# A change to a kernel

A Trainium2 kernel in raw Bass. Each change is traced through the code before it is run; then its result is given, and at the end why.

## The inputs

From the reference program:

~~~python
kernel_name = 'mk_gnn_resnorm_d2_gnn_r16_b51d02'
~~~

The reference program's inputs, by name, type and shape:

~~~text
x: float32 [6250, 32]
src: int32 [106250]
dst: int32 [106250]
edge_attr_3: float32 [106250, 3]
edge_weight: float32 [106250]
edge_weight1: float32 [106250, 1]
L0_gnn_Wl: float32 [3, 32, 256]
L0_gnn_bl: float32 [3, 256]
L0_gnn_Wr: float32 [3, 32, 256]
L0_gnn_br: float32 [3, 256]
L0_gnn_att: float32 [3, 8, 32]
L0_gnn_conv_bias: float32 [3, 32]
L0_gnn_bn_gamma: float32 [3, 32]
L0_gnn_bn_beta: float32 [3, 32]
L1_gnn_w1: float32 [1, 64]
L1_gnn_b1: float32 [64]
L1_gnn_w2: float32 [64, 384]
L1_gnn_b2: float32 [384]
~~~

## The kernel

This version passes the check below. Parts that the changes do not touch are left out, as marked.

~~~python
# ... lines 1 to 3 stand in the diff
import numpy as np
from concourse import mybir
P = 128
N, C, H, LAYERS, E = 6250, 32, 8, 3, 106250
BLOCKS = -(-N // P)
NB = 4 * -(-BLOCKS // 4)
PAIR = 2 * P
PAIRS = -(-E // PAIR)
ROWS = PAIRS + 1
S6 = 6
BODIES = 8
GS = S6 * BODIES
NBODIES = 2 * -(-(PAIRS + BLOCKS - 1) // (2 * S6))
GROUPS = -(-NBODIES // BODIES)
LASTB = NBODIES - (GROUPS - 1) * BODIES
NS = NBODIES * S6
NSP = -(-NS // P) * P
KQ = NSP // P
J = 3
CH = 16
CW = J * PAIR
C1 = C + 1
HC = H * C
AGG = H * C1 + H
ZW = HC + H
# ... lines 29 to 32 left out
SELF = NB // 2
ZS = SELF + NS
QS = NS // J + SELF
AGGS = NS + GROUPS + 1
NUMBERS = NS + 2
LAG = 3
AHEAD = 8
WIDE = 8 + 8 * 5
ALU = mybir.AluOpType
ACT = mybir.ActivationFunctionType
AX = mybir.AxisListType
# ... lines 44 to 49 stand in the diff
    with ctx:
        def sb(name, shape, dt=F32):
            return ctx.enter_context(nc.sbuf_tensor(name, shape, dt))
        def sem(name):
            return ctx.enter_context(nc.semaphore(name))
# ... lines 55 to 61 left out
        w_rows = dram("w_rows", (1, NSP * PAIR))
        v_edges = dram("v_edges", (P, NSP * 2 * 3))
        xn = sb("xn", [P, NB, C])
        hn = sb("hn", [P, NB, C])
# ... lines 66 to 72 stand in the diff
        ident = sb("ident", [P, P])
        iota_f = sb("iota_f", [P, P])
# ... lines 75 to 82 left out
        atts = sb("atts", [P, LAYERS, HC])
# ... lines 84 to 90 left out
        xs = sb("xs", [P, 2, GS, 2, C1])
        dr = sb("dr", [P, S6, PAIR], BF16)
# ... lines 93 to 101 stand in the diff
        pg = sb("pg", [P, J * 2, CH, H])
        mg = sb("mg", [P, J * 2, CH, H])
        fl = sb("fl", [P, 3 * CW + 1], BF16)
# ... lines 105 to 121 left out
        xp = sb("xp", [P, 2, 2, HC])
# ... lines 123 to 126 left out
        psum = ctx.enter_context(nc.psum_tensor("psum", [P, 8, 512], F32))
        def z_ps(r, lo=0, hi=ZW):
            return psum[:, 2 * r:2 * r + 2, lo:hi]
# ... lines 130 to 178 left out
        bsum2 = in_xs([LAYERS * ZW])
        bhb = in_xs([LAYERS * ZW], BF16)
        srow = in_acc([KQ, PAIR], I32)
# ... lines 182 to 188 stand in the diff
        lastr = px[:].rearrange("p a b c -> p (a b c)")[:, 0:KQ * PAIR].rearrange("p (q e) -> p q e", q=KQ)
# ... lines 190 to 199 left out
        tq = in_l1([3, 6, 24])
# ... lines 201 to 213 stand in the diff
        s_set = sem("s_set")
# ... lines 215 to 225 left out
        gat = [sem(f"gat{s}") for s in range(S6)]
        drl = [sem(f"drl{h}") for h in range(2)]
        front_done = sem("front_done")
        xt_done = sem("xt_done")
        xs_done = sem("xs_done")
        z_done = sem("z_done")
# ... lines 232 to 238 stand in the diff
        px_done = sem("px_done")
        pm_done = sem("pm_done")
        agg_done = sem("agg_done")
        acc_done = sem("acc_done")
# ... lines 243 to 267 left out
        gb_done = sem("gb_done")
# ... lines 269 to 271 left out
        h_done = sem("h_done")
# ... lines 273 to 296 left out
        abs1_done = sem("abs1_done")
# ... lines 298 to 303 stand in the diff
        flat_d = dlocs.rearrange("o (q p e) -> p (o q) e", q=KQ, p=P)
# ... lines 305 to 307 left out
        def _(sp):
            sp.dma_start(dsti, dst.rearrange("r e -> (r e)").rearrange("(p e) -> p e", p=P)).then_inc(s_in, 16)
            sp.dma_start(xn[:, 0:BLOCKS, :], x).then_inc(s_in, 16)
            for k in range(3):
                sp.dma_start(wz[32 * k:32 * k + 32, :, 0:HC], Wr.rearrange("l c k -> c l k")).then_inc(s_wt, 16)
            sp.dma_start(wz[96:128, :, 0:HC], Wl.rearrange("l c k -> c l k")).then_inc(s_wt, 16)
            sp.dma_start(watt, att.rearrange("l h c -> (l h c)").partition_broadcast(P)).then_inc(s_wt, 16)
            sp.dma_start(bsum.rearrange("p (l z) -> p l z", l=LAYERS)[:, :, 0:HC], bl.partition_broadcast(P)).then_inc(s_wt, 16)
            sp.dma_start(bsum2.rearrange("p (l z) -> p l z", l=LAYERS)[0:96, :, 0:HC], br.partition_broadcast(96)).then_inc(s_wt, 16)
# ... lines 317 to 347 left out
            def load_places(l, g, i):
                for half in range(2):
                    n = steps_of(l, g, i, 3 * half)
                    k0 = (g * BODIES + i) * S6 + 3 * half
# ... lines 352 to 376 left out
            with sp.Fori(0, NS // S6) as i:
                for half in range(2):
                    k0 = i * S6 + 3 * half
# ... lines 380 to 386 left out
        def _(pool):
# ... lines 388 to 410 left out
            def attention_body(l, i, starts):
                k0 = i * 2 * S6
                for s in range(2 * S6):
# ... lines 414 to 416 left out
                    for t in range(2):
# ... lines 418 to 421 left out
                        if t == 0 and (s >= LAG or not starts):
                            to = rowsets[:, bass.ds((k0 + (2 * GS + s - LAG)) % (2 * GS), 1), :, 0:C].rearrange("p o q c -> p (o q) c") \
# ... lines 424 to 508 left out
        def _(pe):
# ... lines 510 to 517 left out
            pe.matmul(psum[0:1, 3, 0:NSP], rd[:, 0:1], mask, start=True, stop=True).then_inc(s_pe, 1)
            pe.wait_ge(s_set, FIELDS)
            pe.wait_ge(s_rows2, 16 * 2 * KQ)
            for r in range(2 * KQ):
# ... lines 522 to 526 left out
                for f in range(3):
                    last = pe.transpose(psum[:, 5 + 2 * (r % 2), f * P:f * P + P],
                                        vrow.rearrange("p q (e f) -> p q e f", f=3)[:, q, e, f], ident[:])
                last.then_inc(s_tr, 1)
            pe.sem_inc(front_done, AHEAD)
            pe.sem_inc(z_done, AHEAD)
# ... lines 533 to 551 stand in the diff
                              start=True, stop=False)
# ... lines 553 to 588 stand in the diff
                pe.wait_ge(c_ends, q + 1)
                pe.matmul(psum[0:H, 6, 0:4 * CH], sel_h[:], ends[:].rearrange("p a c -> p (a c)"),
# ... lines 591 to 594 left out
                pe.matmul(psum[:, 7, 0:2 * CH], sel_ht[:], carry[:, :, 0:CH], start=True, stop=True).then_inc(c_bk, 1)
# ... lines 596 to 598 left out
                for j in range(J):
                    for k in range(2):
                        last = pe.transpose(tp_ps(j)[:, k * P:(k + 1) * P], run_f[:, (2 * j + k) * P:(2 * j + k + 1) * P], ident[:])
                    last.then_inc(c_tp, 1)
                if more:
                    early_fronts(l, g + 1, (2,))
# ... lines 605 to 614 stand in the diff
                for e in range(2):
                    last = pe.transpose(xt_ps(r)[:, e * P:(e + 1) * P], xw[:, r, e, :], ident[:])
                last.then_inc(front_done, 1)
            def transposed_sums(l, m, r):
                pe.wait_ge(gb_done, AHEAD + l * SELF + m + 1)
                pe.wait_ge(at_done, AHEAD + l * SELF + m - 1)
                for e in range(2):
                    for j in range(2):
                        last = pe.transpose(psum[:, 2 * r, e * HC + j * P:e * HC + (j + 1) * P], gb[:, r, e, j * P:(j + 1) * P], ident[:])
                last.then_inc(gt_done, 1)
            def layer_output(l, m, r):
                pe.wait_ge(at_done, AHEAD + l * SELF + m + 1)
                pe.wait_ge(h_done, AHEAD + l * SELF + m - 1)
                for e in range(2):
                    for j in range(2):
                        last = pe.matmul(psum[:, 4 + r, e * C:(e + 1) * C], at[:, r, e * HC + j * P:e * HC + (j + 1) * P],
                                         wn[:, bass.ds(l, 1), j, :].rearrange("p o c -> p (o c)"),
                                         start=(j == 0), stop=(j == 1))
                last.then_inc(o_done, 1)
            with pe.Fori(0, LAYERS) as l:
# ... lines 635 to 641 stand in the diff
                    pe_group(l, g, True, True)
                pe_maxima(l, GROUPS - 2, True)
                pe_group(l, GROUPS - 1, True, True, LASTB)
                for i in range(LASTB, BODIES):
                    pe_body(l, GROUPS - 1, i, False, True, True)
                pe_maxima(l, GROUPS - 1, False)
                pe_group(l, GROUPS, False, True, LASTB)
                for r in range(2):
# ... lines 650 to 660 stand in the diff
                        transposed_sums(l, i * 2 + r + 1, 1 - r)
                        layer_output(l, i * 2 + r, r)
                transposed_sums(l, SELF - 1, 1)
                layer_output(l, SELF - 2, 0)
                layer_output(l, SELF - 1, 1)
                for k in range(2):
                    pe.wait_ge(n_sum, 2 * l + k + 1)
                    pe.matmul(psum[:, 6 + k, 0:C], ones[:], hsum[:, k, :], start=True, stop=True).then_inc(n_all, 1)
# ... lines 669 to 671 left out
            def radial(k, r):
# ... lines 673 to 675 left out
                for e in range(2):
                    rows = hid[:, r, e * P:(e + 1) * P]
                    last = pe.matmul(psum[:, 2 * r + e, 0:HC + P], rows, w2e[:], start=True, stop=True)
                last.then_inc(rr_done, 1)
            def sum_messages(k, s, batch):
# ... lines 681 to 691 left out
                for e in range(2):
                    last = pe.matmul(parts[:, :, 8], oh[:, r, e, :], msg[:, s // 3, 2 * (s % 3) + e, 0:C], start=(e == 0), stop=(e == 1))
# ... lines 694 to 711 left out
        def _(act):
            op = nc.scalar
            act.sem_inc(xt_done, AHEAD)
            act.sem_inc(lin_done, AHEAD)
            act.sem_inc(pm_done, AHEAD)
            act.sem_inc(abs_done, AHEAD)
            act.sem_inc(relu_done, AHEAD)
# ... lines 719 to 763 stand in the diff
                for i in range(n, n + more_b):
                    act_body(l, g, i, False, b, False, i == n + more_b - 1)
# ... lines 766 to 773 stand in the diff
                    act.wait_ge(c_sub, q * J + j + 1)
                    op.activation(pg[:, 2 * j:2 * j + 2], lg[:, 2 * j:2 * j + 2], ACT.Exp).then_inc(c_pg, 1)
                act.wait_ge(c_mg, (q + 1) * J)
            def self_rows(l, m, r):
                act.wait_ge(front_done, AHEAD + l * ZS + NS + m - 1)
                pair = bass.ds(m * 2, 2) if not isinstance(m, int) else slice(m * 2, m * 2 + 2)
                op.copy(xw[:, r, :, 0:C], xn[:, pair, :])
                op.copy(xw[:, r, :, 96:128], xn[:, pair, :]).then_inc(xw_done, 1)
            def self_keep(l, m, r):
                act.wait_ge(front_done, AHEAD + l * ZS + NS + m + 1)
                act.wait_ge(z_done, AHEAD + l * ZS + NS + m - 1)
# ... lines 785 to 792 stand in the diff
                    act_group(l, g, True, True)
                act_maxima(l, GROUPS - 2, True)
                act_group(l, GROUPS - 1, True, True, LASTB, BODIES - LASTB)
# ... lines 796 to 799 left out
                with act.Fori(0, SELF // 2 - 1) as i:
                    for r in range(2):
                        self_keep(l, i * 2 + r, r)
# ... lines 803 to 813 stand in the diff
                    for r in range(2):
                        m = l * SELF + i * 2 + r
                        act.wait_ge(gt_done, AHEAD + m + 1)
                        act.wait_ge(o_done, AHEAD + m - 1)
                        op.copy(at[:, r, 0:2 * HC], psum[:, 2 * r, 0:2 * HC]).then_inc(at_done, 1)
                act.wait_ge(n_var, l + 1)
                op.activation(hsum[:, 2, :], hsum[:, 2, :], ACT.Sqrt).then_inc(n_sqrt, 1)
            for counter in (hid_done, oh1_done, abs1_done, fq_done):
                act.sem_inc(counter, AHEAD)
# ... lines 823 to 831 left out
            def one_hot1(k, r):
                act.wait_ge(ag1_done, AHEAD + k - 1)
                act.wait_ge(oh1_done, AHEAD + k)
                for e in range(2):
                    last = op.activation(dist[:, e, :], iota_f[:], ACT.Abs, bias=ndloc[:, bass.ds(k, 1), e])
# ... lines 837 to 867 left out
        def _(v):
# ... lines 869 to 872 left out
            op.memset(ones[:], 1.0)
# ... lines 874 to 879 stand in the diff
            op.tensor_scalar(ident[:], iota_f[:], iota_p[:, 0:1], None, ALU.is_equal)
# ... lines 881 to 921 left out
            op.tensor_copy(rd[:, 1:2], psum[0:BLOCKS - 1, 1, 1:2])
            seq(op.tensor_copy(col, psum[0:BLOCKS - 1, 1, 0:2]))
            seq(op.tensor_scalar(mask, iota_k[0:BLOCKS - 1], col[:, 0:1], None, ALU.is_ge))
# ... lines 925 to 931 stand in the diff
            seq(op.tensor_copy(tci, tcol))
# ... lines 933 to 1006 left out
            op.memset(slope[:, 2:3], 1.0)
# ... lines 1008 to 1111 stand in the diff
                v.wait_ge(fl_done, 16 * q + 16)
                op.tensor_scalar(ends[:, 2, :], mask_c[:], open_f[:, CW - 1:CW], None, ALU.mult)
# ... lines 1114 to 1117 left out
            def maxima(l, g, more):
# ... lines 1119 to 1135 left out
                op.tensor_scalar(fhot[:], iota_f[0:H, :], first[:, bass.ds(g, 1)], None, ALU.is_equal)
                v.wait_ge(c_bk, q + 1)
                seq(op.tensor_tensor(back[:], psum[:, 7, 0:2 * CH].rearrange("p (a c) -> p a c", a=2),
# ... lines 1139 to 1145 stand in the diff
                seq(op.tensor_tensor(fix[:, 1:2], carried[0:H, 0:1], run_f[0:H, 0:1], ALU.subtract))
# ... lines 1147 to 1150 left out
                for j in range(J):
                    v.wait_ge(c_tp, q * J + j + 1)
# ... lines 1153 to 1158 left out
                for j in range(J):
                    lasts = laste[:, bass.ds(g * GS, GS), :].rearrange("p (c j) e -> p j e c", j=J)[:, j]
                    op.tensor_tensor(mg[:, 2 * j:2 * j + 2], tp_ps(j).rearrange("p (e c h) -> p e c h", e=2, c=CH),
                                     lasts.unsqueeze(3).to_broadcast([P, 2, CH, H]), ALU.mult).then_inc(c_mg, 1)
# ... lines 1163 to 1183 left out
            def residuals(l, i):
                v.wait_ge(o_done, AHEAD + l * SELF + i * 2 + 2)
                here = hn[:, bass.ds(i * 4, 4), :] if not isinstance(i, int) else hn[:, i * 4:i * 4 + 4, :]
                rows = xn[:, bass.ds(i * 4, 4), :] if not isinstance(i, int) else xn[:, i * 4:i * 4 + 4, :]
# ... lines 1188 to 1191 left out
            with v.Fori(0, LAYERS) as l:
# ... lines 1193 to 1208 left out
                dve_group(l, GROUPS - 1, True, True, LASTB)
                running(l, GROUPS - 1)
                maxima(l, GROUPS - 1, False)
# ... lines 1212 to 1224 stand in the diff
                seq(op.tensor_scalar(g0, den, 0.0, -BIG, ALU.is_equal, ALU.mult))
# ... lines 1226 to 1322 left out
            for counter in (pa_done, pr_done, pb_done, dm_done, dt_done, t_done, q_done, rp_done, msg_done, ad_done):
                v.sem_inc(counter, HELD)
            v.sem_inc(l1_go, 1)
            def prepare(i, half, batch):
                for s in range(3 * half, 3 * half + 3):
                    v.wait_ge(gat[s], 32 * LAYERS * NBODIES + 32 * i + 32)
                f5 = feat[:, 3 * half:3 * half + 3].rearrange("p s e f -> p (s e) f")[:, :, 16:56].rearrange("p n (i v) -> p n i v", i=5)
                unit5 = unit[:, bass.ds(i * S6 + 3 * half, 3)].rearrange("p s e i -> p (s e) i")
                v.wait_ge(dt_done, HELD + batch)
                op.tensor_tensor(tq[:, 0].rearrange("p n (i v) -> p n i v", i=3), f5[:, :, 0:3],
                                 unit5[:, :, 0:3].unsqueeze(3).to_broadcast([P, 6, 3, 8]), ALU.mult).then_inc(dm_done, 1)
            def scalar_product(i, half, batch):
                v.wait_ge(pa_done, HELD + i * S6 + 3 * half - 3)
                v.wait_ge(dm_done, HELD + batch + 1)
# ... lines 1337 to 1346 stand in the diff
                op.tensor_tensor(pa[:, r].rearrange("p e (u t) -> p e u t", t=16),
                                 z_ps(r, 0, 256).rearrange("p e (u t) -> p e u t", t=16),
                                 feat[:, s, :, 0:16].unsqueeze(2).to_broadcast([P, 2, 16, 16]), ALU.mult).then_inc(pa_done, 1)
                if summed is not None:
                    add_messages(summed, b)
                v.wait_ge(q_done, HELD + batch + 1)
                v.wait_ge(fq_done, AHEAD + batch + 1)
                v.wait_ge(ag1_done, AHEAD + k + 1 - S6)
                op.tensor_tensor(
                    pb[:, s].rearrange("p e i (u t) -> p e i u t", t=16),
                    z_ps(r, HC, HC + P).rearrange("p e (u t) -> p e u t", t=16).unsqueeze(2).to_broadcast([P, 2, 3, 8, 16]),
                    gq[:, half, n:n + 2].unsqueeze(3).to_broadcast([P, 2, 3, 8, 16]), ALU.mult).then_inc(pb_done, 1)
                if following is not None:
                    prepare(*following)
                v.wait_ge(pa_done, HELD + k + 1)
                if s % 3 == 0:
                    v.wait_ge(ag1_done, AHEAD + k - 3)
                op.tensor_reduce(msg[:, half, n:n + 2, 24:40], pa[:, r].rearrange("p e (u t) -> p e u t", t=16), AX.X, ALU.add).then_inc(pr_done, 1)
                if following is not None:
                    scalar_product(*following)
                if adds is not None:
                    sum_inputs(adds, (s + 3) % S6)
# ... lines 1369 to 1374 left out
            def sum_inputs(k, s):
                v.wait_ge(ag1_done, AHEAD + k + 1)
                v.wait_ge(ad_done, HELD + k)
                op.tensor_reduce(rp, sums_ps(s % 2), AX.X, ALU.add).then_inc(rp_done, 1)
            def add_messages(k, b):
                v.wait_ge(rp_done, HELD + k + 1)
                sums = acc1[:, bass.ds(b, 1), :].rearrange("p o c -> p (o c)")
                op.tensor_tensor(sums, sums, rp, ALU.add).then_inc(ad_done, 1)
            def two_batches(i, starts):
# ... lines 1384 to 1394 stand in the diff
            for s in range(3):
                products(s, s, 0, following=(0, 1, 1) if s == 2 else None)
            messages(0, 0, 0)
            two_batches(0, True)
# ... lines 1399 to 1410 stand in the diff
                                 acc1[:, :, 0:24].rearrange("p b (i u) -> p b i u", i=3), ALU.add))
# ... lines 1412 to 1437 left out
~~~

## The check

Each version is built for the chip and then run in the instruction-level simulator with its race detector on. The run must end, and the outputs must be finite and agree with the reference within bounds. A version can fail by a data race, a semaphore race, a deadlock, NaN or inf, wrong values, a read of memory that it has not written, or a refusal by the build. The simulator fills memory that was never written with NaN and refuses most reads of bytes that still belong to an earlier tile.

## Change 1, to the kernel above

~~~diff
--- before.py
+++ after.py
@@ -1,3 +1,4 @@
+import itertools
 from contextlib import ExitStack
 from math import pi, sqrt
 import concourse.bass as bass
@@ -44,6 +45,8 @@
 F32, BF16, I32 = mybir.dt.float32, mybir.dt.bfloat16, mybir.dt.int32
 def steps_of(l, g, i, s):
     return l * NS + (g * BODIES + i) * S6 + s
+def pin(engine, count):
+    return count if isinstance(count, int) else engine.snap(count)
 def gatv2_program(nc, x, src, dst, edge_w, edge_v, Wl, bl, Wr, br, att, conv_bias, gamma, beta,
                   w1, b1, w2, b2, out):
     ctx = ExitStack()
@@ -66,7 +69,7 @@
         x3 = sb("x3", [P, NB, 3 * C], BF16)
         acc = sb("acc", [P, NB, AGG])
         self_l = sb("self_l", [P, NB, H])
-        brow = sb("brow", [1, NSP], I32)
+        brow = sb("brow", [1, (NBODIES + 2) * 8], I32)
         srci = sb("srci", [P, NSP, 2], I32)
         ndloc = sb("ndloc", [P, NSP, 2])
         laste = sb("laste", [P, NSP, 2])
@@ -93,9 +96,8 @@
         oht = sb("oht", [P, S6, PAIR], BF16)
         xt = sb("xt", [P, 2, PAIR])
         dist = sb("dist", [P, 2, P])
-        u = sb("u", [P, 2, 2, HC])
-        lr = sb("lr", [P, 2, J, 2, H])
-        lin = sb("lin", [P, 2, J, 2, H])
+        u = sb("u", [P, 2, 2, H, C1])
+        u_flat = u[:].rearrange("p a b h c -> p (a b h c)")[:, 0:4 * HC]
         oh = sb("oh", [P, 3, 2, P])
         px = sb("px", [P, 3, 2, AGG])
         lg = sb("lg", [P, J * 2, CH, H])
@@ -182,7 +184,7 @@
         drow = in_acc([KQ, PAIR], I32)
         dl = in_xs([KQ, PAIR])
         srcf = in_xs([KQ, PAIR])
-        key = u[:].rearrange("p a b c -> p (a b) c")
+        key = u_flat.rearrange("p (q e) -> p q e", q=KQ)
         kw = gate[:].rearrange("p a b c -> p (a b c)")[:, 0:KQ * (PAIR + 2)].rearrange("p (q e) -> p q e", q=KQ)
         dlb = gate[:].rearrange("p a b c -> p (a b c)")[:, KQ * (PAIR + 2):KQ * (PAIR + 2 + P)].bitcast(BF16).rearrange("p (q e) -> p q e", q=KQ)
         valid = gb[:].rearrange("p a b c -> p (a b c)")[:, 0:KQ * PAIR].rearrange("p (q e) -> p q e", q=KQ)
@@ -201,13 +203,13 @@
         gq = in_l1([2, 6, 3, 16])
         msg = in_l1([2, 6, C + 8])
         stat = in_l1([4, NB])
-        pa = u[:]
+        pa = u_flat.rearrange("p (r e c) -> p r e c", r=2, e=2)
         hid = xt
         w2e = sb("w2e", [P, 384])
         pb = xs[:].rearrange("p a b c d -> p (a b c d)")[:, 0:S6 * 768].rearrange("p (a e i x) -> p a e i x", a=S6, e=2, i=3)
         w2raw = xs[:].rearrange("p a b c d -> p (a b c d)")[0:65, 2048:2048 + 384]
         w1c = sb("w1c", [64, 2])
-        kwins = [t[:].rearrange("p a b c -> p (a b c)")[:, 0:CW + 2] for t in (xp, u)]
+        kwins = [xp[:].rearrange("p a b c -> p (a b c)")[:, 0:CW + 2], u_flat[:, 0:CW + 2]]
         s_in = sem("s_in")
         s_wt = sem("s_wt")
         s_iota = sem("s_iota")
@@ -232,7 +234,6 @@
         u_done = sem("u_done")
         r_done = sem("r_done")
         lin_done = sem("lin_done")
-        l_done = sem("l_done")
         oht_done = sem("oht_done")
         abs_done = sem("abs_done")
         relu_done = sem("relu_done")
@@ -298,6 +299,11 @@
         ag1_done = sem("ag1_done")
         passed = sem("passed")
         s_out = sem("s_out")
+        names = itertools.count()
+        def blocks_from(engine, t, j, n):
+            regs = [engine.alloc_register(f"block{next(names)}") for _ in range(n)]
+            engine.load(regs, brow[0:1, t * 8 + j:t * 8 + j + n] if isinstance(t, int) else brow[0:1, bass.ds(t * 8 + j, n)])
+            return [engine.snap(r, donate=True, min_val=0, max_val=BLOCKS - 1) for r in regs]
         block = ctx.enter_context(nc.Block())
         flat_w = w_rows.rearrange("o (q p e) -> p (o q) e", q=KQ, p=P)
         flat_k = keys[:, 1:1 + NSP * PAIR].rearrange("o (q p e) -> p (o q) e", q=KQ, p=P)
@@ -533,19 +539,20 @@
             pe.sem_inc(agg_done, AHEAD)
             pe.sem_inc(gt_done, AHEAD)
             pe.sem_inc(o_done, AHEAD)
-            def front(l, k, s, t):
+            def front(zk, mk, s, gathered, b):
                 r = s % 2
-                pe.wait_ge(gat[s], 32 * t + 32)
-                pe.wait_ge(xt_done, AHEAD + l * ZS + k - 1)
+                pe.wait_ge(gat[s], gathered + 32)
+                pe.wait_ge(xt_done, AHEAD + zk - 1)
                 for e in range(2):
                     pe.transpose(xt_ps(r)[:, e * P:(e + 1) * P], xg[:, s, e, :], ident[:])
-                b = pe.value_load(brow[0:1, bass.ds(k, 1)], min_val=0, max_val=BLOCKS - 1)
-                pe.wait_ge(oht_done, AHEAD + l * NS + k + 1)
+                if isinstance(b, tuple):
+                    b = blocks_from(pe, b[0], b[1], 1)[0]
+                pe.wait_ge(oht_done, AHEAD + mk + 1)
                 pe.matmul(xt_ps(r)[0:96, 0:PAIR], x3[:, bass.ds(b, 1), :].rearrange("p o c -> p (o c)"),
                           oht[:, s, :], start=True, stop=True).then_inc(front_done, 1)
-            def zed(l, n, r):
-                pe.wait_ge(xt_done, AHEAD + l * ZS + n + 1)
-                pe.wait_ge(lin_done, AHEAD + l * ZS + n - 1)
+            def zed(l, zn, r):
+                pe.wait_ge(xt_done, AHEAD + zn + 1)
+                pe.wait_ge(lin_done, AHEAD + zn - 1)
                 for e in range(2):
                     out_z = z_ps(r)[:, e, :]
                     pe.matmul(out_z, xt[:, r, e * P:(e + 1) * P], wz[:, bass.ds(l, 1), :].rearrange("p o z -> p (o z)"),
@@ -553,36 +560,40 @@
                     last = pe.matmul(out_z, ones_b[:], bz[:, bass.ds(l, 1), :].rearrange("p o z -> p (o z)"),
                                      start=False, stop=True)
                 last.then_inc(z_done, 1)
-            def aggregate(l, g, k, s):
+            def aggregate(m, added, s):
                 r = s % 2
-                m = l * NS + k
                 pe.wait_ge(relu_done, AHEAD + m + 1)
+                pe.wait_ge(pm_done, AHEAD + m + 1)
                 pe.wait_ge(px_done, AHEAD + m + 1)
-                pe.wait_ge(pm_done, AHEAD + m + 1)
-                pe.wait_ge(acc_done, AHEAD + l * AGGS + 2 + g + k - 1)
+                pe.wait_ge(acc_done, AHEAD + added + 1)
                 for e in range(2):
                     last = pe.matmul(agg_ps(r), oh[:, s % 3, e, :], px[:, s % 3, e, :], start=(e == 0), stop=(e == 1))
                 last.then_inc(agg_done, 1)
             def pe_body(l, g, i, a, b, ends_group):
                 k0 = (g * BODIES + i) * S6
-                t = l * NBODIES + g * BODIES + i
+                gathered = pin(pe, (l * NBODIES + g * BODIES + i) * 32)
+                z0 = pin(pe, l * ZS + k0)
+                m0 = pin(pe, l * NS + k0)
+                added = pin(pe, l * AGGS + g - 1 + k0 - GS)
+                fronts = min(S6, S6 - 4 if ends_group else S6) if a else 0
+                at_blocks = blocks_from(pe, g * BODIES + i + 1, 0, fronts) if fronts else None
                 for s in range(S6):
-                    if a and (s + 4 < S6 or not ends_group):
-                        front(l, k0 + s + 4, (s + 4) % S6, t + (s + 4) // S6)
+                    if s < fronts:
+                        front(z0 + (s + 4), m0 + (s + 4), (s + 4) % S6, gathered + 32 * ((s + 4) // S6), at_blocks[s])
                     if b:
-                        aggregate(l, g - 1, k0 - GS + s, s)
+                        aggregate(m0 + (s - GS), added + s, s)
                     if a and (s + 2 < S6 or not ends_group):
-                        zed(l, k0 + s + 2, s % 2)
+                        zed(l, z0 + (s + 2), s % 2)
             def pe_group(l, g, a, b, n=BODIES):
                 with pe.Fori(0, n - 1) as i:
                     pe_body(l, g, i, a, b, False)
                 pe_body(l, g, n - 1, a, b, True)
             def early_fronts(l, g, steps):
                 for s in steps:
-                    front(l, g * GS + s, s, l * NBODIES + g * BODIES)
+                    front(l * ZS + g * GS + s, l * NS + g * GS + s, s, (l * NBODIES + g * BODIES) * 32, (g * BODIES, 2 + s))
             def pe_maxima(l, g, more):
                 q = l * GROUPS + g
-                pe.wait_ge(l_done, AHEAD + l * QS + ((g + 1) * CH if more else NS // J))
+                pe.wait_ge(r_done, AHEAD + l * ZS + ((g + 1) * GS if more else NS))
                 for k in range(2 * J):
                     last = pe.transpose(lt_ps[:, k * P:(k + 1) * P], lg[:, k].rearrange("p c h -> p (c h)"), ident[:])
                 last.then_inc(c_lt, 1)
@@ -605,10 +616,10 @@
                 pe.wait_ge(c_fd, q + 1)
                 pe.matmul(psum[:, 6, 0:H], fhot[:], fixd[:], start=True, stop=True).then_inc(c_fn, 1)
                 if more:
-                    zed(l, (g + 1) * GS, 0)
+                    zed(l, l * ZS + (g + 1) * GS, 0)
                     early_fronts(l, g + 1, (3,))
                     pe.wait_ge(c_mg, (q + 1) * J)
-                    zed(l, (g + 1) * GS + 1, 1)
+                    zed(l, l * ZS + (g + 1) * GS + 1, 1)
             def self_front(l, m, r):
                 pe.wait_ge(xw_done, AHEAD + l * SELF + m + 1)
                 pe.wait_ge(xt_done, AHEAD + l * ZS + NS + m - 1)
@@ -635,7 +646,7 @@
                 pe.wait_ge(x3_new, l + 1)
                 early_fronts(l, 0, (0, 1, 2, 3))
                 for s in range(2):
-                    zed(l, s, s)
+                    zed(l, l * ZS + s, s)
                 pe_group(l, 0, True, False)
                 with pe.Fori(1, GROUPS - 1) as g:
                     pe_maxima(l, g - 1, True)
@@ -650,11 +661,11 @@
                     self_front(l, r, r)
                 with pe.Fori(0, SELF // 2 - 1) as i:
                     for r in range(2):
-                        zed(l, NS + i * 2 + r, r)
+                        zed(l, l * ZS + NS + i * 2 + r, r)
                     for r in range(2):
                         self_front(l, i * 2 + 2 + r, r)
                 for r in range(2):
-                    zed(l, NS + SELF - 2 + r, r)
+                    zed(l, l * ZS + NS + SELF - 2 + r, r)
                 transposed_sums(l, 0, 0)
                 with pe.Fori(0, SELF // 2 - 1) as i:
                     for r in range(2):
@@ -719,45 +730,44 @@
             act.sem_inc(xw_done, AHEAD)
             act.sem_inc(at_done, AHEAD)
             act.wait_ge(s_ready, 2)
-            def one_hot(l, k, r):
-                act.wait_ge(agg_done, AHEAD + l * NS + k - 2)
-                act.wait_ge(relu_done, AHEAD + l * NS + k)
+            def one_hot(m, k, r):
+                act.wait_ge(agg_done, AHEAD + m - 2)
+                act.wait_ge(relu_done, AHEAD + m)
                 for e in range(2):
                     last = op.activation(dist[:, e, :], iota_f[:], ACT.Abs,
                                          bias=ndloc[:, bass.ds(k, 1), e])
                 last.then_inc(abs_done, 1)
-                act.wait_ge(abs_done, AHEAD + l * NS + k + 1)
+                act.wait_ge(abs_done, AHEAD + m + 1)
                 op.activation(oh[:, r], dist[:], ACT.Relu, bias=1.0, scale=-1.0).then_inc(relu_done, 1)
-            def keep(l, g, i, k, s):
+            def keep(zk, s):
                 r = s % 2
-                act.wait_ge(front_done, AHEAD + l * ZS + k + 1)
-                act.wait_ge(z_done, AHEAD + l * ZS + k - 1)
+                act.wait_ge(front_done, AHEAD + zk + 1)
+                act.wait_ge(z_done, AHEAD + zk - 1)
                 op.copy(xt[:, r, :], xt_ps(r)[:, 0:PAIR]).then_inc(xt_done, 1)
-            def linear(l, n, r, q, c, j):
-                if j == 0:
-                    act.wait_ge(l_done, AHEAD + l * QS + q - 1)
-                act.wait_ge(u_done, AHEAD + l * ZS + n + 1)
-                op.copy(lin[:, c, j], z_ps(r, HC, ZW)).then_inc(lin_done, 1)
-            def weights_of(l, g, i, s):
-                k0 = (g * BODIES + i) * S6
+            def linear(zn, r):
+                act.wait_ge(u_done, AHEAD + zn + 1)
+                op.copy(u[:, r, :, :, C], z_ps(r, HC, ZW)).then_inc(lin_done, 1)
+            def weights_of(m, k, i, s):
                 c, j = i * 2 + s // J, s % J
-                one_hot(l, k0 + s, s % 3)
+                one_hot(m, k, s % 3)
                 op.copy(px[:, s % 3, :, H * C1:AGG],
                         mg[:, 2 * j:2 * j + 2, bass.ds(c, 1), :].rearrange("p e o h -> p e (o h)")).then_inc(pm_done, 1)
             def act_body(l, g, i, a, b, ends_group, ends_b=None):
-                k0 = (g * BODIES + i) * S6
+                k0 = pin(act, (g * BODIES + i) * S6)
+                z0 = pin(act, l * ZS + k0)
+                m0 = pin(act, l * NS + k0 - GS)
                 for s in range(S6):
+                    if a:
+                        linear(z0 + s, s % 2)
                     if b and (s + 1 < S6 or not (ends_group if ends_b is None else ends_b)):
-                        weights_of(l, g - 1, i, s + 1)
-                    if a:
-                        linear(l, k0 + s, s % 2, (g * BODIES + i) * 2 + s // J, s // J, s % J)
+                        weights_of(m0 + (s + 1), k0 + (s + 1 - GS), i, s + 1)
                     if a and (s + 3 < S6 or not ends_group):
-                        keep(l, g, i, k0 + s + 3, s + 3)
+                        keep(z0 + (s + 3), s + 3)
             def act_group(l, g, a, b, n=BODIES, more_b=0):
                 if a:
-                    keep(l, g, 0, g * GS + 2, 2)
+                    keep(l * ZS + g * GS + 2, 2)
                 if b:
-                    weights_of(l, g - 1, 0, 0)
+                    weights_of(l * NS + (g - 1) * GS, (g - 1) * GS, 0, 0)
                 with act.Fori(0, n - 1) as i:
                     act_body(l, g, i, a, b, False)
                 act_body(l, g, n - 1, a, b, True, more_b == 0)
@@ -766,8 +776,8 @@
             def act_maxima(l, g, more):
                 q = l * GROUPS + g
                 if more:
-                    keep(l, g + 1, 0, (g + 1) * GS, 0)
-                    keep(l, g + 1, 0, (g + 1) * GS + 1, 1)
+                    keep(l * ZS + (g + 1) * GS, 0)
+                    keep(l * ZS + (g + 1) * GS + 1, 1)
                 act.wait_ge(c_fx, q + 1)
                 op.activation(fix[:, 2:3], fix[:, 1:2], ACT.Exp).then_inc(c_fe, 1)
                 for j in range(J):
@@ -785,8 +795,8 @@
                 op.copy(xt[:, r, :], xt_ps(r)[:, 0:PAIR]).then_inc(xt_done, 1)
             with act.Fori(0, LAYERS) as l:
                 act.wait_ge(x_new, l + 1)
-                keep(l, 0, 0, 0, 0)
-                keep(l, 0, 0, 1, 1)
+                keep(l * ZS, 0)
+                keep(l * ZS + 1, 1)
                 act_group(l, 0, True, False)
                 with act.Fori(1, GROUPS - 1) as g:
                     act_maxima(l, g - 1, True)
@@ -803,11 +813,11 @@
                     for r in range(2):
                         self_rows(l, i * 2 + 2 + r, r)
                     for r in range(2):
-                        linear(l, NS + i * 2 + r, r, NS // J + i * 2 + r, r, 0)
+                        linear(l * ZS + NS + i * 2 + r, r)
                 for r in range(2):
                     self_keep(l, SELF - 2 + r, r)
                 for r in range(2):
-                    linear(l, NS + SELF - 2 + r, r, NS // J + SELF - 2 + r, r, 0)
+                    linear(l * ZS + NS + SELF - 2 + r, r)
                 act.wait_ge(f_exp, l + 1)
                 op.activation(gate[:, 0:2], gate[:, 0:2], ACT.Exp).then_inc(f_gate, 1)
                 with act.Fori(0, SELF // 2) as i:
@@ -874,6 +884,7 @@
             op.memset(ones_b[:], 1.0)
             op.memset(bz[:], 0.0)
             op.memset(zero1[:], -2.0)
+            op.memset(brow[:], 0)
             op.memset(cnt, 0.0)
             op.memset(xn[:, BLOCKS:NB, :], 0.0)
             v.wait_ge(s_iota, 6)
@@ -925,7 +936,9 @@
             v.sem_inc(s_set, 1)
             v.wait_ge(s_pe, 3)
             steps = psum[:, 2, 0:2 * KQ].rearrange("p (q t) -> p q t", t=2)
-            op.tensor_copy(brow[:], psum[0:1, 3, 0:NSP])
+            by_body = brow[:].rearrange("o (t j) -> o t j", j=8)
+            op.tensor_copy(by_body[:, 0, 2:S6], psum[0:1, 3, 0:S6 - 2])
+            op.tensor_copy(by_body[:, 1:NBODIES + 1, 0:S6], psum[0:1, 3, S6 - 2:S6 - 2 + NS].rearrange("o (t j) -> o t j", j=S6))
             op.tensor_scalar(bcol, steps[:, :, 0], float(P), None, ALU.mult)
             seq(op.tensor_tensor(tcol, kcol, steps[:, :, 1], ALU.add))
             seq(op.tensor_scalar(tcol, tcol, float(PAIRS), None, ALU.min))
@@ -1008,104 +1021,81 @@
             op.memset(real[:, BLOCKS - 1:NB], 0.0)
             seq(None)
             op.tensor_scalar(real[:, BLOCKS - 1:BLOCKS], iota_p[:], float(N - (BLOCKS - 1) * P), None, ALU.is_lt)
-            for counter in (u_done, r_done, l_done, oht_done, px_done, acc_done, gb_done, h_done):
+            for counter in (u_done, r_done, oht_done, px_done, acc_done, gb_done, h_done):
                 v.sem_inc(counter, AHEAD)
             v.sem_inc(c_end, 1)
             v.wait_ge(s_flst, 16 * GROUPS)
             seq(None)
             v.sem_inc(s_ready, 1)
-            def one_hot_t(l, g, i, k, s):
-                v.wait_ge(drl[s // 3 % 2], 16 * (l * NBODIES + g * BODIES + i + s // S6) + 16)
-                v.wait_ge(front_done, AHEAD + l * ZS + k + 1 - S6)
+            def one_hot_t(loaded, zk, s):
+                v.wait_ge(drl[s // 3 % 2], loaded + 16 * (s // S6) + 16)
+                v.wait_ge(front_done, AHEAD + zk + 1 - S6)
                 op.tensor_scalar(oht[:, s % S6, :], dr[:, s % S6, :], iota_p[:, 0:1], None, ALU.is_equal).then_inc(oht_done, 1)
-            def weighted(l, n, r):
-                v.wait_ge(z_done, AHEAD + l * ZS + n + 1)
-                v.wait_ge(r_done, AHEAD + l * ZS + n - 1)
+            def weighted(l, zn, r):
+                v.wait_ge(z_done, AHEAD + zn + 1)
+                v.wait_ge(r_done, AHEAD + zn - 1)
                 op.scalar_tensor_tensor(
-                    u[:, r], z_ps(r, 0, HC), 0.0,
-                    atts[:, bass.ds(l, 1), :].to_broadcast([P, 2, HC]), ALU.max, ALU.mult).then_inc(u_done, 1)
-            def over_channels(l, n, r, q, c, j):
-                if j == 0:
-                    v.wait_ge(l_done, AHEAD + l * QS + q - 1)
-                v.wait_ge(u_done, AHEAD + l * ZS + n + 1)
-                op.tensor_reduce(lr[:, c, j], u[:, r].rearrange("p e (h c) -> p e h c", h=H), AX.X, ALU.add).then_inc(r_done, 1)
-            def logits(l, n, c, steps, to):
-                v.wait_ge(r_done, AHEAD + l * ZS + n + 1)
-                v.wait_ge(lin_done, AHEAD + l * ZS + n + 1)
-                op.tensor_tensor(to, lr[:, c, 0:steps].rearrange("p j e h -> p (j e) h"),
-                                 lin[:, c, 0:steps].rearrange("p j e h -> p (j e) h"), ALU.add).then_inc(l_done, 1)
-            def chunk_logits(l, g, i, half):
-                n = ((g * BODIES + i) * 2 + half) * J + J - 1
-                logits(l, n, half, J, lg[:, :, bass.ds(i * 2 + half, 1), :].rearrange("p k o h -> p (k o) h"))
-            def weigh_rows(l, g, i, k, s):
+                    u[:, r, :, :, 0:C], z_ps(r, 0, HC).rearrange("p e (h c) -> p e h c", h=H), 0.0,
+                    atts[:, bass.ds(l, 1), :].rearrange("p o (h c) -> p o h c", h=H).to_broadcast([P, 2, H, C]),
+                    ALU.max, ALU.mult).then_inc(u_done, 1)
+            def over_channels(zn, r, to):
+                v.wait_ge(u_done, AHEAD + zn + 1)
+                v.wait_ge(lin_done, AHEAD + zn + 1)
+                op.tensor_reduce(to, u[:, r], AX.X, ALU.add).then_inc(r_done, 1)
+            def logits_at(c, j):
+                return lg[:, 2 * j:2 * j + 2, bass.ds(c, 1) if not isinstance(c, int) else slice(c, c + 1), :].rearrange("p e o h -> p e (o h)")
+            def weigh_rows(m, ring, i, s):
                 r, c, j = s % 3, i * 2 + s // J, s % J
-                m = l * NS + k
                 v.wait_ge(xs_done, AHEAD + m + 1)
                 v.wait_ge(agg_done, AHEAD + m - 2)
-                rows = xs[:, bass.ds((l * GROUPS + g) % 2, 1), bass.ds(i * S6 + s, 1), :, :].rearrange("p o q e c -> p (o q e) c")
+                rows = xs[:].rearrange("p g s q c -> p (g s) q c")[:, bass.ds(ring + s, 1), :, :].rearrange("p o e c -> p (o e) c")
                 op.tensor_tensor(
                     px[:, r, :, 0:H * C1].rearrange("p e (h c) -> p e h c", h=H),
                     rows.unsqueeze(2).to_broadcast([P, 2, H, C1]),
                     pg[:, 2 * j:2 * j + 2, bass.ds(c, 1), :].rearrange("p e o h -> p e (o h)").unsqueeze(3).to_broadcast([P, 2, H, C1]),
                     ALU.mult).then_inc(px_done, 1)
-            def block_at(k):
-                return v.value_load(brow[0:1, bass.ds(k, 1)], min_val=0, max_val=BLOCKS - 1)
-            def add_sums(l, g, k, r, b):
-                v.wait_ge(agg_done, AHEAD + l * NS + k + 1)
-                v.wait_ge(acc_done, AHEAD + l * AGGS + 2 + g + k)
+            def add_sums(m, added, r, b):
+                v.wait_ge(agg_done, AHEAD + m + 1)
+                v.wait_ge(acc_done, AHEAD + added + 2)
                 sums = acc[:, bass.ds(b, 1), :].rearrange("p o a -> p (o a)")
                 op.tensor_tensor(sums, sums, agg_ps(r), ALU.add).then_inc(acc_done, 1)
             def dve_body(l, g, i, a, b, starts_group, ends_group):
                 k0 = (g * BODIES + i) * S6
-                ahead = None
+                z0 = pin(v, l * ZS + k0) if a else None
+                loaded = pin(v, (l * NBODIES + g * BODIES + i) * 16) if a else None
+                if b:
+                    m0 = pin(v, l * NS + k0 - GS)
+                    added = pin(v, l * AGGS + g - 1 + k0 - GS)
+                    ring = pin(v, (l * GROUPS + g - 1) % 2 * GS + i * S6)
                 for s in range(S6):
-                    r = s % 2
-                    adds = b and (s > 1 or not starts_group)
+                    if a:
+                        weighted(l, z0 + s, s % 2)
                     if b:
-                        weigh_rows(l, g - 1, i, k0 - GS + s, s)
-                    if adds and not a:
-                        add_sums(l, g - 1, k0 - GS + s - 2, r, block_at(k0 - GS + s - 2))
-                    if adds and a and s == 0:
-                        ahead = block_at(k0 - GS - 2)
-                    if a and s == 0:
-                        one_hot_t(l, g, i, k0 + 5, 5)
-                    if a and s == 0 and not starts_group:
-                        chunk_logits(l, g, i - 1, 1)
-                    if adds and a:
-                        add_sums(l, g - 1, k0 - GS + s - 2, r, ahead)
-                    if a and s == J:
-                        chunk_logits(l, g, i, 0)
-                    if a and s > 0 and (s + 5 < S6 or not ends_group):
-                        one_hot_t(l, g, i, k0 + s + 5, s + 5)
+                        weigh_rows(m0 + s, ring, i, s)
+                    if b and s == 0:
+                        at_blocks = blocks_from(v, (g - 1) * BODIES + i, 0, S6)
                     if a:
-                        weighted(l, k0 + s, r)
-                    if b and a and s + 1 < S6 and (s > 0 or not starts_group):
-                        ahead = block_at(k0 - GS + s - 1)
-                    if b and a and ends_group and s + 1 == S6:
-                        ahead = block_at(k0 - GS + s - 1)
-                    if a:
-                        over_channels(l, k0 + s, r, (g * BODIES + i) * 2 + s // J, s // J, s % J)
-                return ahead
+                        over_channels(z0 + s, s % 2, logits_at(i * 2 + s // J, s % J))
+                    if b and (s > 1 or not starts_group):
+                        add_sums(m0 + (s - 2), added + (s - 2), s % 2, at_blocks[s])
+                    if a and (s + 5 < S6 or not ends_group):
+                        one_hot_t(loaded, z0 + (s + 5), s + 5)
             def dve_group(l, g, a, b, n=BODIES):
                 dve_body(l, g, 0, a, b, True, False)
                 with v.Fori(1, n - 1) as i:
                     dve_body(l, g, i, a, b, False, False)
-                ahead = dve_body(l, g, n - 1, a, b, False, True)
-                whole = a and b and n == BODIES
-                if whole:
-                    last = block_at(g * GS - 1)
-                if a:
-                    chunk_logits(l, g, n - 1, 1)
+                dve_body(l, g, n - 1, a, b, False, True)
                 if a and b:
                     for i in range(n, BODIES):
                         dve_body(l, g, i, False, True, False, True)
                 if b:
-                    k = min(g * GS, NS) if isinstance(g, int) else g * GS
-                    add_sums(l, g - 1, k - 2, 0, ahead if whole else block_at(k - 2))
-                    add_sums(l, g - 1, k - 1, 1, last if whole else block_at(k - 1))
+                    t = min(g * BODIES, NBODIES) if isinstance(g, int) else g * BODIES
+                    last = blocks_from(v, t, 0, 2)
+                    for s in range(2):
+                        add_sums(l * NS + t * S6 - 2 + s, l * AGGS + g - 1 + t * S6 - 2 + s, s, last[s])
             def early_places(l, g, steps):
                 for s in steps:
-                    one_hot_t(l, g, 0, g * GS + s, s)
+                    one_hot_t((l * NBODIES + g * BODIES) * 16, l * ZS + g * GS + s, s)
             open_f, open_b = fl[:, CW + 1:2 * CW + 1], fl[:, 2 * CW + 1:3 * CW + 1]
             def running(l, g):
                 q = l * GROUPS + g
@@ -1139,7 +1129,7 @@
                                      mask_c[:].unsqueeze(1).to_broadcast([P, 2, CH]), ALU.mult))
                 seq(op.tensor_reduce(carried[:], back[:], AX.X, ALU.add))
                 op.scalar_tensor_tensor(run_f[:], open_f, carried[:, 0:1], run_f[:], ALU.add, ALU.max)
-                b = v.value_load(brow[0:1, bass.ds(g * GS, 1)], min_val=0, max_val=BLOCKS - 1)
+                b = blocks_from(v, g * BODIES, 2, 1)[0]
                 seq(None)
                 seq(op.scalar_tensor_tensor(run_f[:], open_b, carried[:, 1:2], run_f[:], ALU.add, ALU.max))
                 v.sem_inc(c_t, 1)
@@ -1212,13 +1202,11 @@
                 dve_group(l, GROUPS, False, True, LASTB)
                 with v.Fori(0, SELF // 2) as i:
                     for r in range(2):
-                        weighted(l, NS + i * 2 + r, r)
+                        weighted(l, l * ZS + NS + i * 2 + r, r)
                     for r in range(2):
-                        over_channels(l, NS + i * 2 + r, r, NS // J + i * 2 + r, r, 0)
-                    for r in range(2):
-                        logits(l, NS + i * 2 + r, r, 1, self_l[:, bass.ds(i * 4 + 2 * r, 2), :])
+                        over_channels(l * ZS + NS + i * 2 + r, r, self_l[:, bass.ds(i * 4 + 2 * r, 2), :])
                 v.wait_ge(acc_done, AHEAD + (l + 1) * AGGS)
-                v.wait_ge(l_done, AHEAD + (l + 1) * QS)
+                v.wait_ge(r_done, AHEAD + (l + 1) * ZS)
                 sums = acc[:, :, 0:H * C1].rearrange("p b (h c) -> p b h c", h=H)
                 den, top = sums[:, :, :, C], acc[:, :, H * C1:AGG]
                 g0, g1, g2, g3 = (gate[:, k] for k in range(4))
@@ -1337,10 +1325,11 @@
                 op.tensor_reduce(feat[:, 3 * half:3 * half + 3].rearrange("p s e f -> p (s e) f")[:, :, 0:8],
                                  tq[:, 0].rearrange("p n (i v) -> p n v i", i=3), AX.X, ALU.add).then_inc(dt_done, 1)
             def block_of(k):
-                return v.value_load(brow[0:1, bass.ds(k, 1)], min_val=0, max_val=BLOCKS - 1)
-            def products(k, s, batch, adds=None, summed=None, following=None):
+                t, j = k
+                return blocks_from(v, t, 2 + j if j < S6 - 2 else j - (S6 - 2) + 8, 1)[0]
+            def products(k, s, batch, adds=None, summed=None, following=None, home=None):
                 r, half, n = s % 2, s // 3, 2 * (s % 3)
-                b = block_of(summed) if summed is not None else None
+                b = block_of(home) if summed is not None else None
                 v.wait_ge(rr_done, AHEAD + k + 1)
                 v.wait_ge(dt_done, HELD + batch + 1)
                 v.wait_ge(pr_done, HELD + k - 1)
@@ -1384,11 +1373,11 @@
                 k = i * S6
                 for s in range(3):
                     products(k + 3 + s, 3 + s, 2 * i + 1, k + s, None if starts and s == 0 else k + s - 1,
-                             (i + 1, 0, 2 * i + 2) if s == 2 else None)
+                             (i + 1, 0, 2 * i + 2) if s == 2 else None, (i, s - 1) if s else (i - 1, S6 - 1))
                 messages(k + 3, 1, 2 * i + 1)
                 for s in range(3):
                     products(k + 6 + s, s, 2 * i + 2, k + 3 + s, k + 2 + s,
-                             (i + 1, 1, 2 * i + 3) if s == 2 else None)
+                             (i + 1, 1, 2 * i + 3) if s == 2 else None, (i, 2 + s))
                 messages(k + 6, 0, 2 * i + 2)
             prepare(0, 0, 0)
             scalar_product(0, 0, 0)
@@ -1399,12 +1388,12 @@
             with v.Fori(1, NS // S6 - 1) as i:
                 two_batches(i, False)
             for s in range(3):
-                products(NS - 3 + s, 3 + s, NS // 3 - 1, NS - S6 + s, NS - S6 + s - 1)
+                products(NS - 3 + s, 3 + s, NS // 3 - 1, NS - S6 + s, NS - S6 + s - 1, None, (NBODIES - 1, s - 1) if s else (NBODIES - 2, S6 - 1))
             messages(NS - 3, 1, NS // 3 - 1)
-            add_messages(NS - 4, block_of(NS - 4))
+            add_messages(NS - 4, block_of((NBODIES - 1, 2)))
             for s in range(3):
                 sum_inputs(NS - 3 + s, 3 + s)
-                add_messages(NS - 3 + s, block_of(NS - 3 + s))
+                add_messages(NS - 3 + s, block_of((NBODIES - 1, 3 + s)))
             v.wait_ge(ad_done, HELD + NS)
             seq(op.tensor_tensor(xn[:, :, 0:8], xn[:, :, 0:8], acc1[:, :, 24:32], ALU.add))
             seq(op.tensor_tensor(xn[:, :, 8:C].rearrange("p b (u i) -> p b i u", i=3), xn[:, :, 8:C].rearrange("p b (u i) -> p b i u", i=3),
~~~

### Trace

1. Inventory in diff order.
- `pin` and `itertools` are added.
- `brow` becomes `[1, (NBODIES + 2) * 8]`, and `blocks_from` loads n registers from it.
- `u` becomes `[P,2,2,H,C1]` with the alias `u_flat`, used by `key`, `pa` and `kwins`. `lr`, `lin` and `l_done` go.
- PE: `front`, `zed`, `aggregate`, `pe_body` and `early_fronts` take precomputed counts; `pe_maxima` waits on `r_done`.
- ACT: `linear` writes `u[..., C]`, and comes before `weights_of`.
- DVE: `brow` is cleared and filled by body; `weighted`, `over_channels`, `weigh_rows`, `add_sums`, `dve_body` and `dve_group` change; the self rows write `self_l` directly.
- Last stage: `block_of` takes a pair, and `products` takes `home`.

2. Constants. PAIRS = 416, BLOCKS = 49, NB = 52, NBODIES = 2*ceil(464/12) = 78, GROUPS = 10, LASTB = 6, NS = 468, NSP = 512, SELF = 26, ZS = 494, AGGS = 479. `brow` has 640 words, 512 bytes more than before. `u` grows by 128 bytes, while `lr` and `lin` free 768, so space shrinks.

3. `brow` layout. Row 0, columns 2..5, takes steps 0..3. Rows 1..78, columns 0..5, take `psum[0:1, 3, 4:472]`, that is steps 4..471, inside the 512 columns that the matmul writes. So step k sits at row (k+2)//6, column (k+2)%6. Are the holes read? Group 1, body 0 on DVE loads row 0, columns 0..5; columns 0 and 1 are never copied. `op.memset(brow[:], 0)` writes them, and zero is within the bounds 0..48.

4. PE indices. `blocks_from(pe, g * BODIES + i + 1, 0, fronts)` gives entry s the step 6(t+1)+s-2 = k0+s+4, which `front` wants. At a group's end `fronts` = min(6, 2) = 2, matching the old `s + 4 < S6`. The last row is 78 of 0..79. `early_fronts` uses row g*8, column 2+s, hence step 48g+s, with s at most 3. The gather wait, 32t + 32*((s+4)//6) + 32, is unchanged.

5. DVE indices. `blocks_from(v, (g - 1) * BODIES + i, 0, S6)` gives entry s the step k0-48+s-2, the one `add_sums(m0 + (s - 2), ...)` adds. At the tail with g = 10, t = min(80, 78) = 78 and entries 0 and 1 are steps 466 and 467. With g = 9, t = 72 gives 430 and 431, the end of group 8, after the extra bodies 6 and 7. `maxima` uses row 8g, column 2, which is step 48g.

6. Counters. `aggregate` waits for `acc_done` at `AHEAD + added + s + 1`, with added = l*479+g-1+k0-48; the old value 2+(g-1)+k-1 is the same. `add_sums` waits at added+(s-2)+2, the old 2+(g-1)+k. `ring` = ((l*10+g-1)%2)*48+6i, so ring+s is at most 48+42+5 = 95 of 96.

7. Can `over_channels` read `u` half written? It waits for `u_done` at zn+1 and `lin_done` at zn+1, so both the 32 products and column C have landed. Can `linear(zn)` overwrite column C under the reduce of zn-2? `linear` waits for `u_done` zn+1; that `weighted` first waited for `r_done` at `AHEAD + zn - 1`, which is that reduce. Can `weighted(zn+2)` overtake `linear(zn)`? Its `r_done` wait implies the reduce of zn, which itself waited for `lin_done`. All three orders come from completion semaphores.

8. PSUM on banks 2r and 2r+1. `weighted` and `linear` read them one after the other through `u_done`. `zed(zn)` waits for `lin_done` at zn-1, so the linear of zn-2 is finished. The Trainium skill's collision rule, no two engines on one bank and quadrant at once, is met here.

9. `pe_maxima` now fires on `r_done` >= l*494+(g+1)*48, earlier than the tail `add_sums`. Could `lt_ps` hit a bank that those still read? Its definition is not printed. The old `l_done` of the last chunk also came before the two tail `add_sums`, which cover both `agg_ps` slots, so that overlap was already possible there. For the z banks, the final reduce implies that the final `weighted` and `linear` are done. Each `r_done` step also writes its own part of `lg`, so the transposes find all 48 steps.

10. `lg` is now written from s = 0 of the next group instead of s = 3. ACT's `Exp` reads `lg` and raises `c_pg`; the DVE wait on it is in omitted lines. `weigh_rows(s)` precedes `over_channels(s)` and reads the `pg` of the same j with no `c_pg` wait of its own. Its correctness already needs that Exp to be finished, which covers the same j of `lg`.

11. Deadlock, middle trip p. DVE p needs `zed(p)` from PE p-2, `linear(p)`, which opens ACT p and needs only `weighted(p)`, and aggregate p-2. PE p needs oht p+4 from DVE p-1, `keep(p+2)` from ACT p-1, `px` and `add_sums(p-2)` from DVE p, and `linear(p)` before `zed(p+2)`. ACT p-1 needs aggregate p-3 for `weights_of(p)`, then front p+2 and zed p from PE p-2. Every edge goes to an earlier trip or an earlier point of the same trip. In the last body `one_hot_t` for step 5 comes at the end of DVE s = 0, and PE asks for it in s = 1. In the self rows both `weighted` calls precede both reduces, so `linear` can proceed.

12. Operands. The `weighted` output has 33-word rows over e and h, which merge into one dimension of 16; its inputs merge h and c. `u[:, r]` reduces `[P,2,8,33]` to `[P,2,8]`, matching `logits_at` and the two `self_l` blocks. The PSUM input is the only PSUM tensor of `weighted`, within the one allowed. `u_flat` gives 4*256 for `key` and `pa`, and 770 for `kwins`.

13. Last stage. `block_of((t, j))`: j < 4 goes to row t, column 2+j; j = 4 and 5 go to row t+1, columns 0 and 1. `two_batches` passes (i-1, 5) for 6i-1, (i, s-1), then (i, 2+s). At the end NS-7 = (76, 5), NS-4 = (77, 2), and NS-3+s = (77, 3+s). All agree, and the unused (-1, 5) is not evaluated because `summed` is None.

14. Build questions. In group 0, PE pins `added` = -49 and ACT pins `m0` = -48 at l = 0, both unused there. DVE holds up to eleven values a body. The Trainium skill does not say what `snap` does with a negative value or how many registers exist, so neither supports a failure.

15. Weighing. No printed line yields a fault. The riskiest new access is ACT's write of `u[..., C]` beside DVE's work; it is closed by `v.wait_ge(lin_done, AHEAD + zn + 1)` in `over_channels` together with the `r_done` wait in `weighted`. The residue is the builder's register handling. The forecast is a pass.

Verdict before the run: it passes the check (chance of passing: 80 in 100).

### Result

The version passed the check. It also gave the right result on a Trainium2 chip.

## Why change 1 passed

A near version failed with a data race:

~~~text
PsumBankConflict: PSUM bank conflict (core 0): Activation READ(psum) and the earlier DVE READ(psum) both use PSUM bank 0, partitions 0-31, and nothing orders them: the earlier instruction is DVE instruction #245 and engine Activation is only synchronized with DVE instructions through #243.
[cut]
~~~

From that version to this one:

~~~diff
--- before.py
+++ after.py
@@ -553,5 +553,4 @@
             def zed(l, zn, r):
                 pe.wait_ge(xt_done, AHEAD + zn + 1)
-                pe.wait_ge(u_done, AHEAD + zn - 1)
                 pe.wait_ge(lin_done, AHEAD + zn - 1)
                 for e in range(2):
@@ -747,6 +746,5 @@
                 op.copy(xt[:, r, :], xt_ps(r)[:, 0:PAIR]).then_inc(xt_done, 1)
             def linear(zn, r):
-                act.wait_ge(z_done, AHEAD + zn + 1)
-                act.wait_ge(r_done, AHEAD + zn - 1)
+                act.wait_ge(u_done, AHEAD + zn + 1)
                 op.copy(u[:, r, :, :, C], z_ps(r, HC, ZW)).then_inc(lin_done, 1)
             def weights_of(m, k, i, s):
~~~

The riskiest spot is the pair of readers of one z slot. `z_ps(r)` covers banks 2r and 2r+1. DVE's `weighted` reads columns 0 to HC of it, and ACT's `linear` reads HC to ZW in the same banks and partitions. Disjoint columns do not help: the Trainium skill's PSUM page states that two engines may not access one bank and quadrant at once, reads against reads included. That rule decides the case.

Here `act.wait_ge(u_done, AHEAD + zn + 1)` holds `linear` until `weighted` of the same step has completed. The kernel before the change has the same wait, written with `l * ZS + n`.

The near version waited for `z_done` at zn+1 and `r_done` at zn-1. The first shows that the matmuls landed; the second shows that the reduce two steps earlier is over. Neither orders ACT after the current `weighted`. The message reports an Activation read and DVE read #245 in bank 0, with ACT ordered only through #243. The pair is likely `linear` and `weighted` at r = 0; the message prints no operands.

The same wait protects column C of `u`. `weighted` waited for `r_done` at zn-1, so the reduce of zn-2 is over before `linear` rewrites that slot. `over_channels` waits for both `u_done` and `lin_done` before reading it. `zed` waits for `lin_done` at zn-1, which now implies that both readers of the slot are finished.

The trace in hindsight. The forecast was right. Step 8 decided it: `weighted` and `linear` read the banks "one after the other through `u_done`", exactly the order the near version lacked. Step 7 closed the three hazards on `u`. The recount agrees: NBODIES 78, `brow` 640 words, steps 4 to 471 in rows 1 to 78, and eleven DVE values a body.

Step 9 rested on the unprinted `lt_ps`, and step 10 on the omitted wait for `c_pg`. Step 14 left negative pins and register count open; the build and run settle that these did not stop this version. Step 15 named the write of column C as the riskiest access, while the near run failed on the bank read, which step 8 had covered.

To carry over. When a wait between two engines that read one PSUM tile is replaced, check that the new waits still order those two reads in each bank and quadrant, even if their columns are disjoint; a wait on the producing matmul does not.
